# A change to a kernel

A Trainium2 kernel in Tile for eight cores. Each change is traced through the code before it is run; then its result is given, and at the end why.

## The inputs

From the reference program:

~~~python
kernel_name = 'mk_recurrent_d1_jaxref_r8_9c4b99'
~~~

The reference program's inputs, by name, type and shape, before any split over the cores:

~~~text
L0_attn_u: bfloat16 [2, 1024, 512]
L0_attn_Lambda_ri: bfloat16 [64, 2]
L0_attn_p_ri: bfloat16 [64, 2]
L0_attn_q_ri: bfloat16 [64, 2]
L0_attn_Vc_ri: bfloat16 [64, 64, 2]
L0_attn_Ct_ri: bfloat16 [1, 64, 2]
L0_attn_Bp: bfloat16 [64, 1]
L0_attn_D: bfloat16 [1]
L0_attn_log_step: bfloat16 [1]
L0_ffn_w1: bfloat16 [1376, 512]
L0_ffn_w3: bfloat16 [1376, 512]
L0_ffn_w2: bfloat16 [512, 1376]
L0_ffn_lora_A1: bfloat16 [16, 512]
L0_ffn_lora_B1: bfloat16 [1376, 16]
L0_ffn_lora_A3: bfloat16 [16, 512]
L0_ffn_lora_B3: bfloat16 [1376, 16]
L0_ffn_lora_A2: bfloat16 [16, 1376]
L0_ffn_lora_B2: bfloat16 [512, 16]
~~~

## The kernel

This version passes the check below. Parts that the changes do not touch are left out, as marked.

~~~python
import math
import ml_dtypes
import numpy as np
import concourse.bass as bass
import concourse.tile as tile
from concourse import mybir
from concourse.libnrt import (
    PhysicalAddress,
    get_dma_mask_from_physical,
    logical_to_physical_core_id,
)
F32 = mybir.dt.float32
BF16 = mybir.dt.bfloat16
ALU = mybir.AluOpType
ACTF = mybir.ActivationFunctionType
AX = mybir.AxisListType
ENG = mybir.EngineType
DIM, HID, R, NST, L = 512, 1376, 16, 64, 512
U32 = mybir.dt.uint32
SEG = 172
NWARM = 9
GROUP = [list(range(8))]
def input_shard_spec():
    return {"L0_attn_u": ("core_a", ("core_b", "hbm"), None)}
def _tables():
    l = np.arange(L)
    al = np.pi * l / L
    c, sn = np.cos(al), np.sin(al)
    c[L // 2] = 0.0
    cs = np.stack([c, sn]).reshape(2, 2, L // 2).transpose(1, 0, 2)
    cs = np.repeat(cs.reshape(2, L), 64, axis=0).astype(np.float32)
    r = np.arange(128)[:, None, None]
    u = np.arange(4)[None, ::-1, None]
    k = np.arange(4)[None, None, :]
    w = np.exp(1j * np.pi * (128 * k + r) / L) * np.exp(1j * np.pi * k * u / 2)
    w = w * np.exp(2j * np.pi * r * u / L) / L
    wre = np.stack([w.real, -w.imag], axis=-1)
    wim = np.stack([w.imag, w.real], axis=-1)
    wz = np.concatenate([wre, wim], axis=1).reshape(128, 64)
    cr = np.cos(np.pi * (128 * np.arange(4)[None, :] + np.arange(128)[:, None]) / L)
    ph = 2 * np.pi * np.arange(128)[:, None] * np.arange(128)[None, ::-1] / 128
    two = np.zeros((128, 128))
    two[0:64] = np.tile(np.eye(64), (1, 2))
    tab = np.concatenate([cr, wz, two], axis=1).astype(np.float32)
    dft = np.concatenate([np.cos(ph), -np.sin(ph)], axis=1).astype(np.float32)
    return tuple(np.ascontiguousarray(a) for a in (tab, dft, cs))
def kernel(tc: tile.TileContext, ins: dict, outs: list) -> None:
    nc = tc.nc
    V, S, G, PE = nc.vector, nc.scalar, nc.gpsimd, nc.tensor
    x_d = ins["L0_attn_u"][0]
    out_d = outs[0].rearrange("b t d -> (b t) d")
    w1, w3, w2 = ins["L0_ffn_w1"], ins["L0_ffn_w3"], ins["L0_ffn_w2"]
    eye = np.eye(128)
    tab_n, dft_n, cs_n = _tables()
    tab_d = nc.inline_tensor(tab_n, name="tab_r")
    dft_d = nc.inline_tensor(dft_n, name="tab_dft")
    cs_d = nc.inline_tensor(cs_n, name="tab_cs")
    id_d = nc.inline_tensor(
        np.concatenate([eye, eye[::-1]], axis=1).astype(ml_dtypes.bfloat16), name="tab_id"
    )
    kpad = nc.dram_tensor("kpad", [1, 128 + L], BF16)
    with (
        tc.sbuf_pool(name="keep", bufs=1) as kp,
        tc.sbuf_pool(name="work", bufs=3) as wk,
        tc.psum_pool(name="ph", bufs=2) as ph,
        tc.psum_pool(name="po", bufs=1) as po,
        tc.psum_pool(name="pt", bufs=2) as pt,
    ):
        def dap(t, off, ap):
            v = t[tuple([slice(0, 1)] + [slice(None)] * (len(t.shape) - 1))]
            return bass.AP(tensor=v.tensor, offset=v.offset + off, ap=ap)
        x = kp.tile([128, 2, DIM], BF16, name="x")
        idj = kp.tile([128, 256], BF16, name="idj")
        ident = idj[:, 0:128]
        x1 = [kp.tile([128, 8, 256], BF16, name=f"x1_{t}") for t in range(2)]
        x1.append(kp.tile([128, 4, 256], BF16, name="x1_2"))
        x3 = [kp.tile([128, 8, 256], BF16, name=f"x3_{t}") for t in range(2)]
# ... lines 78 to 86 stand in the diff
        bp = kp.tile([NST, NST], BF16, name="bp")
        ls = kp.tile([NST, 1], BF16, name="ls")
        dsk = kp.tile([1, 1], BF16, name="dsk")
        tab = kp.tile([128, 196], F32, name="tab")
        dft = kp.tile([128, 256], F32, name="dft")
        cs = kp.tile([128, L], F32, name="cs")
        def ldw(eng, xt, w, t):
            for n in range(2):
                for a2 in range(2):
                    p = 64 * n + 32 * a2
                    if t < 2:
                        src = dap(w, (2 * t + n) * DIM + 256 * a2,
                                  [[4 * DIM, 32], [SEG * DIM, 8], [1, 256]])
                    else:
# ... lines 101 to 114 stand in the diff
        zer = kp.tile([128, 1], F32, name="zer")
        wz = kp.tile([128, 512], BF16, name="wz")
        zro = kp.tile([1, 128], BF16, name="zro")
# ... lines 118 to 125 stand in the diff
        y3 = [kp.tile([128, 4, 4, 32, 2], BF16, name=f"y3_{t}") for t in range(5)]
        yr = kp.tile([128, 4, 4, 32, 2], BF16, name="yr")
        y2f = kp.tile([128, 2, 2, 17, 32, 2], BF16, name="y2f")
        y2b = kp.tile([128, 3, 17, 32], BF16, name="y2b")
        b2x = kp.tile([128, 4, 4, 32], BF16, name="b2x")
        b2T = kp.tile([128, DIM], BF16, name="b2T")
        s_sb = kp.tile([128, 2, L], BF16, name="s_sb")
        low2 = kp.tile([128, 256], BF16, name="low2")
        ops = [po.tile([128, DIM], F32, name=f"op{t}") for t in range(2)]
        order = tc.manual_schedule()
        order.__enter__()
        nc.sync.dma_start(out=x[:, 0, :], in_=x_d[0:128, :])
        S.dma_start(out=x[:, 1, :], in_=x_d[128:256, :])
        nc.sync.dma_start(out=idj[:], in_=id_d[:, :])
        V.memset(zer[:], 0.0)
# ... lines 141 to 147 stand in the diff
        for i, nm in enumerate(("L0_ffn_lora_A1", "L0_ffn_lora_A3")):
            SY.dma_start(out=aa[32 * i : 32 * i + R, :], in_=ins[nm][:, :])
        for i in range(2):
            SY.dma_start(
                out=bs[i][:].rearrange("j a n t r -> j (a n) (t r)"),
# ... lines 153 to 163 stand in the diff
        ldp(1, "p_ri")
        ldp(2, "Ct_ri")
# ... lines 166 to 194 stand in the diff
        warm(8, 512)
        mvs, rss, ves = [], [], []
        for t in range(2):
            mvs.append(wk.tile([128, 2], F32, name="mv"))
            rss.append(wk.tile([128, 1], F32, name="rs"))
            ves.append(wk.tile([128, 1], F32, name="ve"))
        def stats(t):
            st = wk.tile([128, 6], F32, name="st")
            V.bn_stats(out=st[:], in_=x[:, t, :])
            return st
        def rstd(t, st):
            V.bn_aggr(out=mvs[t][:], in_=st[:])
            V.tensor_scalar_add(out=ves[t][:], in0=mvs[t][:, 1:2], scalar1=1e-5)
            G.tensor_tensor(out=rss[t][:], in0=ves[t][:], in1=mh[:], op=ALU.pow)
        def norm(t):
            V.tensor_scalar(
                out=xn[:, t, :], in0=x[:, t, :], scalar1=mvs[t][:, 0:1], scalar2=rss[t][:],
                op0=ALU.subtract, op1=ALU.mult,
            )
        rstd(0, stats(0))
        G.dma_start(out=vc[:], in_=ins["L0_attn_Vc_ri"][:, :, :])
        st1 = stats(1)
        norm(0)
        rstd(1, st1)
        norm(1)
        def flip(y, xt):
            V.transpose(
                y[:].rearrange("p q a j e -> p q a (j e)").bitcast(U32),
                xt.bitcast(U32).rearrange("p a (i q) -> p q a i", q=4),
            )
        def fl(y, xs, u):
            flip(y[u], xs[u // 2][:, slice(u % 2, 8, 2) if u < 4 else slice(0, 4), :])
        G.dma_start(out=bp[:], in_=dap(ins["L0_attn_Bp"], 0, [[0, NST], [1, NST]]))
# ... lines 228 to 233 stand in the diff
                pool, nm = (ph, "hp") if t and h else (pt, "tp")
                tp = pool.tile([128, 4, 128], BF16, name=nm)
                tps.append(tp)
                for k in range(4):
                    for n in range(2):
# ... lines 239 to 328 stand in the diff
            tp = pt.tile([128, 4, 128], BF16, name="tp")
# ... lines 330 to 404 stand in the diff
        aps = [list(d) for d in rem.ap]
        V.transpose(
            y2b[:, 2].rearrange("p b (n s) -> p b n s", n=2),
            bass.AP(tensor=rem.tensor, offset=rem.offset, ap=aps[:2] + [[SEG, 2]] + aps[2:]),
        )
        tp = pt.tile([128, 4, 128], BF16, name="tp")
        for k in range(4):
            PE.transpose(tp[:, k, :], b2x[:, k].rearrange("p c r -> p (c r)"), ident)
        S.copy(out=b2T[:].rearrange("p (f k) -> p k f", k=4), in_=tp[:])
        def w2c(g, n):
            if g < 4:
# ... lines 416 to 463 stand in the diff
                phys = [
                    logical_to_physical_core_id(base + r, arm.node_id_4, trn_type="TRN2")
                    for r in range(8)
                ]
                masks = [get_dma_mask_from_physical(phys[r], phys[0]) for r in range(8)]
                if rank == 0:
                    cc.wait_entry_barrier(synchronizes=shared)
                    ov = out_d.rearrange("(r t p) d -> t p r d", t=2, p=128)
                    for i, (t, c0, c1) in enumerate(pieces):
                        nc.sync.dma_start(out=ov[t][:, 0, c0:c1], in_=fin[i][:])
                    for i, (t, c0, c1) in enumerate(pieces):
                        n = sum(bin(masks[r]).count("1") for r in range(1, 8))
                        cc.wait_inc(cc.sems[i], n, acquire=[res[i][:]])
# ... lines 477 to 483 stand in the diff
                        )
class S4:
    def __init__(self, nc, kp, pt, prm, vc, bp, ls, dsk, cst, tab, dft, kpad, anti):
        self.__dict__.update(
# ... lines 488 to 494 stand in the diff
        G.memset(one[:], math.e)
        par = self.par = kp.tile([NST, 27], F32, name="par")
# ... lines 497 to 510 stand in the diff
        G.tensor_tensor(out=sig, in0=one[:], in1=nls[:], op=ALU.pow)
        G.tensor_scalar(out=sig, in0=sig, scalar1=2.0, scalar2=None, op0=ALU.mult)
        G.tensor_scalar(out=par[:, 24:25], in0=pf[:, 0, 0:1], scalar1=-1.0, scalar2=None, op0=ALU.mult)
        G.tensor_copy(out=par[:, 25:26], in_=pf[:, 0, 1:2])
        G.tensor_copy(out=Q[:, :, 0], in_=T[:, :, 1])
        G.tensor_scalar(out=Q[:, :, 1], in0=T[:, :, 0], scalar1=-1.0, scalar2=None, op0=ALU.mult)
        pv = par[:, 0:12].rearrange("p (j i c) -> p j i c", j=2, i=3)
        vf = pv[:, :, 0:2, :]
        ma = kp.tile([NST, 2, 2, 2], F32, name="ma")
        mb = kp.tile([NST, 2, 2, 2], F32, name="mb")
        for m, src, c in ((ma, T, 0), (mb, Q, 1)):
            G.tensor_tensor(
                out=m[:], in0=src[:].unsqueeze(1).broadcast_to([NST, 2, 2, 2]),
                in1=pf[:, 2:4, c : c + 1].unsqueeze(3).broadcast_to([NST, 2, 2, 2]), op=ALU.mult,
            )
        G.tensor_tensor(out=vf, in0=ma[:], in1=mb[:], op=ALU.add)
        def neg(o, i):
            G.tensor_scalar(out=o, in0=i, scalar1=-1.0, scalar2=None, op0=ALU.mult)
        neg(pv[:, 0, 2, 0:1], pv[:, 0, 1, 1:2])
        G.tensor_copy(out=pv[:, 0, 2, 1:2], in_=pv[:, 0, 1, 0:1])
        G.tensor_copy(out=pv[:, 1, 2, 0:1], in_=pv[:, 1, 0, 1:2])
        neg(pv[:, 1, 2, 1:2], pv[:, 1, 0, 0:1])
        vff = par[:, 0:12].rearrange("p (a c) -> p a c", c=2)
        vef = par[:, 12:24].rearrange("p (a c) -> p a c", c=2)
        G.tensor_copy(out=vef[:, :, 0], in_=vff[:, :, 1])
        neg(vef[:, :, 1], vff[:, :, 0])
        self.dz = kp.tile([1, 4], BF16, name="dz")
        G.memset(self.dz[:], 0.0)
        G.tensor_copy(out=self.dz[:, 3:4], in_=self.dsk[:])
    def replicate(self):
        nc, kp = self.nc, self.kp
        pps = self.pt.tile([128, 27], F32, name="tp")
        nc.tensor.matmul(
            pps[:], lhsT=self.tab[0:64, 68:196], rhs=self.par[:], start=True, stop=True
        )
        self.pr2 = kp.tile([128, 27], F32, name="pr2")
        nc.scalar.copy(out=self.pr2[:], in_=pps[:])
    def grid_a(self):
        nc, kp, pr2 = self.nc, self.kp, self.pr2
        V, G, S = nc.vector, nc.gpsimd, nc.scalar
        H = L // 2
        C, Sn = self.cst[:, 0:H], self.cst[:, H:L]
        fe = self.fe = kp.tile([128, 2, H], F32, name="fe")
        sq = kp.tile([128, 2, H], F32, name="sq")
        t1 = kp.tile([128, H], F32, name="t1")
        t2 = kp.tile([128, H], F32, name="t2")
        S.mul(out=t1[:], in_=C, mul=pr2[:, 25:26])
        S.mul(out=t2[:], in_=Sn, mul=pr2[:, 26:27])
        V.tensor_tensor(out=fe[:, 1], in0=t2[:], in1=t1[:], op=ALU.subtract)
        S.mul(out=fe[:, 0], in_=C, mul=pr2[:, 24:25])
        self.sq = sq
        S.activation(out=sq[:], in_=fe[:], func=ACTF.Square)
    def grid_b(self):
        nc, kp, sq = self.nc, self.kp, self.sq
        d2 = self.d2 = kp.tile([128, L // 2], F32, name="d2")
        nc.vector.tensor_tensor(out=d2[:], in0=sq[:, 0], in1=sq[:, 1], op=ALU.add)
        nc.vector.reciprocal(out=d2[:], in_=d2[:])
    def grid_c(self):
        nc, kp = self.nc, self.kp
        H = L // 2
        ge = self.ge = kp.tile([128, 2, H], F32, name="ge")
        nc.vector.tensor_tensor(
            out=ge[:], in0=self.fe[:], in1=self.d2[:].unsqueeze(1).broadcast_to([128, 2, H]),
            op=ALU.mult,
        )
    def kernel_a(self):
        nc, kp, pt, tab = self.nc, self.kp, self.pt, self.tab
        V, G, PE, S = nc.vector, nc.gpsimd, nc.tensor, nc.scalar
        kk = self.kk = kp.tile([128, 4, 6, 2], F32, name="kk")
        for c in range(4):
            if c % 2 == 0:
                kkp = pt.tile([128, 2, 12], F32, name="tp")
            p = slice(64 * (c // 2), 64 * (c // 2) + 64)
            q = 128 * (c % 2)
            for j in range(2):
                PE.matmul(
                    kkp[:, c % 2, :], lhsT=self.ge[p, j, q : q + 128],
                    rhs=self.pr2[p, 12 * j : 12 * j + 12], start=j == 0, stop=j == 1,
                    tile_position=(64 * (c // 2), 0),
                )
            if c % 2:
                S.copy(out=kk[:, c - 1 : c + 1].rearrange("p a b c -> p a (b c)"), in_=kkp[:])
    def chain(self):
        nc, kp, tab, kk = self.nc, self.kp, self.tab, self.kk
        V = nc.vector
# ... lines 596 to 598 left out
        def bc(ap):
            return ap.unsqueeze(2).broadcast_to([128, 4, 2])
        den, dsq, rm = tl("den"), tl("dsq"), tl("rm", (128, 4))
        V.tensor_tensor(out=den[:], in0=kk[:, :, 4, :], in1=bc(cr), op=ALU.mult)
        m = tl("mm", (128, 4, 2, 2, 2))
        for i, k in enumerate((3, 5)):
            V.tensor_tensor(
                out=m[:, :, i], in0=kk[:, :, 1:3, :],
                in1=kk[:, :, k, :].unsqueeze(3).broadcast_to([128, 4, 2, 2]), op=ALU.mult,
            )
        V.tensor_scalar_add(out=den[:, :, 0], in0=den[:, :, 0], scalar1=1.0)
        p4 = tl("p4", (128, 4, 2, 2))
        V.tensor_tensor(out=p4[:], in0=m[:, :, :, 0, :], in1=m[:, :, :, 1, :], op=ALU.add)
        V.tensor_tensor(out=dsq[:], in0=den[:], in1=den[:], op=ALU.mult)
        nm = tl("nm", (128, 4, 2, 2))
        V.tensor_tensor(
            out=nm[:], in0=p4[:], in1=den[:].unsqueeze(3).broadcast_to([128, 4, 2, 2]), op=ALU.mult
        )
        V.tensor_tensor(out=rm[:], in0=dsq[:, :, 0], in1=dsq[:, :, 1], op=ALU.add)
        A = tl("at")
        V.tensor_tensor(out=A[:], in0=nm[:, :, 0], in1=nm[:, :, 1], op=ALU.add)
        V.reciprocal(out=rm[:], in_=rm[:])
        V.tensor_tensor(out=rm[:], in0=rm[:], in1=cr, op=ALU.mult)
        V.tensor_tensor(out=A[:], in0=A[:], in1=bc(rm[:]), op=ALU.mult)
        V.tensor_tensor(out=A[:], in0=kk[:, :, 0, :], in1=A[:], op=ALU.subtract)
        zp = tl("zp", (128, 8, 8))
        V.tensor_tensor(
            out=zp[:], in0=tab[:, 4:68].rearrange("p (a b) -> p a b", a=8),
            in1=A[:].rearrange("p a b -> p (a b)").unsqueeze(1).broadcast_to([128, 8, 8]),
            op=ALU.mult,
        )
        self.z = kp.tile([128, 8], F32, name="z")
        V.reduce_sum(out=self.z[:], in_=zp[:], axis=AX.X)
    def kernel_b(self):
        nc, kp, pt, tab = self.nc, self.kp, self.pt, self.tab
        V, PE, S = nc.vector, nc.tensor, nc.scalar
        z = self.z
        kps = pt.tile([128, 4], F32, name="tp")
        PE.matmul(kps[:], lhsT=self.dft[:, 0:128], rhs=z[:, 0:4], start=True, stop=False)
        PE.matmul(kps[:], lhsT=self.dft[:, 128:256], rhs=z[:, 4:8], start=False, stop=False)
        PE.matmul(kps[:], lhsT=self.anti[0:1, :], rhs=self.dz[:], start=False, stop=True)
        kbf = kp.tile([128, 4], BF16, name="kbf")
        S.copy(out=kbf[:], in_=kps[:])
        kpad = self.kpad
        nc.sync.dma_start(out=kpad[0, 0:L].rearrange("(p u) -> p u", u=4), in_=kbf[:])
        base = kpad[0:1, :]
        rd = bass.AP(tensor=base.tensor, offset=base.offset, ap=[[1, 128], [1, L]])
        self.hrev = kp.tile([128, L], BF16, name="hrev")
        nc.sync.dma_start(out=self.hrev[:], in_=rd)
~~~

## The check

Each version is built for the chip and then run in the instruction-level simulator with its race detector on. The run must end, and the outputs must be finite and agree with the reference within bounds. A version can fail by a data race, a semaphore race, a deadlock, NaN or inf, wrong values, a read of memory that it has not written, or a refusal by the build. The simulator fills memory that was never written with NaN and refuses most reads of bytes that still belong to an earlier tile. Tile gives a tile its slot at its first write; tiles of one tag take their slots in the order in which the code first writes them, while other ready work may be reordered; a deadlock over slots is found when the kernel is built. The race detector takes semaphore waits and drains, with what follows from them, as order. Queue order serves between TensorE's matmuls and transposes, except in the row-tile case below; on another engine it does not order a compute instruction's write after an earlier compute instruction's read, whatever the distance. It also counts as data races, when nothing orders them, two engines on one PSUM bank and 32-partition quadrant, reads included; two matmuls from different row tiles of one tiling mode into one bank and quadrant; and two Pool instructions in which different Q7 cores both read or both write the same 16 partitions, the cores being counted from each operand's start partition. A wait on an engine's compute instruction covers its earlier compute instructions. Most reads of SBUF or PSUM bytes last written under another tensor's name are refused, padding included.

## Change 1, to the kernel above

~~~diff
--- before.py
+++ after.py
@@ -78,9 +78,11 @@
         x3.append(kp.tile([128, 4, 256], BF16, name="x3_2"))
         xr = kp.tile([128, 4, 256], BF16, name="xr")
         x2 = kp.tile([128, 17, 348], BF16, name="x2")
-        aa = kp.tile([64, DIM], BF16, name="aa")
+        aa = kp.tile([128, DIM], BF16, name="aa")
         bs = [kp.tile([32, 4, 2, 4, R], BF16, name=f"bs{i}") for i in range(2)]
-        bb = kp.tile([32, 6, 4, 2, 2, 32], BF16, name="bb")
+        bl = [kp.tile([44, 8, R], BF16, name=f"bl{i}") for i in range(2)]
+        bb = kp.tile([32, 5, 4, 2, 2, 32], BF16, name="bb")
+        br = kp.tile([64, 8, 2, 2, 32], BF16, name="br")
         b2 = kp.tile([128, 4, R], BF16, name="b2")
         prm = kp.tile([NST, 4, 2], BF16, name="prm")
         vc = kp.tile([NST, NST, 2], BF16, name="vc")
@@ -101,14 +103,9 @@
                         src = dap(w, (SEG * n + 128) * DIM + 256 * a2,
                                   [[DIM, 32], [2 * SEG * DIM, 4], [1, 256]])
                     eng.dma_start(out=xt[p : p + 32], in_=src)
-        def late(i, n):
+        def late(i):
             G.dma_start(
-                out=bb[:, 4, :, n, i, 0:R],
-                in_=dap(ins[LB[i]], (SEG * n + 128) * R, [[R, 32], [2 * SEG * R, 4], [1, R]]),
-            )
-            G.dma_start(
-                out=bb[16 * n : 16 * n + 12, 5, :, i, i, 0:R],
-                in_=dap(ins[LB[i]], (SEG * n + 160) * R, [[R, 12], [2 * SEG * R, 4], [1, R]]),
+                out=bl[i][:], in_=dap(ins[LB[i]], 128 * R, [[R, 44], [SEG * R, 8], [1, R]])
             )
         LB = ("L0_ffn_lora_B1", "L0_ffn_lora_B3")
         mh = kp.tile([128, 1], F32, name="mh")
@@ -118,8 +115,9 @@
         xn = kp.tile([128, 2, DIM], BF16, name="xn")
         xnT = [kp.tile([128, 4, 256], BF16, name=f"xnT{i}") for i in range(2)]
         xnS = kp.tile([128, 4, 256], BF16, name="xnS")
-        low = kp.tile([128, 2, 256], BF16, name="low")
-        aT = kp.tile([128, 8, 64], BF16, name="aT")
+        low = kp.tile([128, 256], BF16, name="low")
+        lowt = kp.tile([128, 256], F32, name="lowt")
+        aT = kp.tile([128, 4, 128], BF16, name="aT")
         bT = kp.tile([128, 6, 128], BF16, name="bT")
         gT = kp.tile([128, 6, 2, 256], BF16, name="gT")
         y1 = [kp.tile([128, 4, 4, 32, 2], BF16, name=f"y1_{t}") for t in range(5)]
@@ -141,7 +139,7 @@
         V.memset(wz[:], 0.0)
         V.memset(mh[:], -0.5)
         V.memset(bb[:], 0.0)
-        G.memset(aa[:], 0.0)
+        G.memset(aa[0:64], 0.0)
         SY = nc.sync
         ldw(SY, x1[0], w1, 0)
         ldw(SY, x3[0], w3, 0)
@@ -153,11 +151,9 @@
                 in_=dap(ins[LB[i]], 0, [[4 * R, 32], [SEG * R, 8], [1, 4 * R]]),
             )
         ldw(SY, x1[1], w1, 1)
+        ldw(SY, x3[1], w3, 1)
         SY.dma_start(out=tab[:], in_=tab_d[:, :])
         SY.dma_start(out=cs[:], in_=cs_d[:, :])
-        ldw(SY, x3[1], w3, 1)
-        ldw(SY, x1[2], w1, 2)
-        ldw(SY, x3[2], w3, 2)
         def ldp(i, nm):
             G.dma_start(out=prm[:, i, :], in_=dap(ins["L0_attn_" + nm], 0, [[2, NST], [1, 2]]))
         ldp(0, "Lambda_ri")
@@ -166,29 +162,36 @@
         S.activation(out=zro[:], in_=wz[0:1, 0:128], func=ACTF.Silu)
         S.copy(out=xr[:].rearrange("p a d -> p (a d)")[:, 0:512], in_=wz[:])
         S.copy(out=xr[:].rearrange("p a d -> p (a d)")[:, 512:1024], in_=wz[:])
-        S.copy(out=low[:].rearrange("p a d -> p (a d)"), in_=wz[:])
+        S.copy(out=bT[:, 5], in_=wz[:, 0:128])
         S.copy(out=x2[:, 16, 0:348], in_=wz[:, 0:348])
         S.copy(out=x2[:, 0:16, 344:348], in_=wz[:, 0:64].rearrange("p (a d) -> p a d", d=4))
+        def ld2(a):
+            SY.dma_start(
+                out=x2[32 * a : 32 * a + 32, 0:16, 0:344],
+                in_=w2[:, 344 * a : 344 * (a + 1)].rearrange("(b j) o -> j b o", j=32),
+            )
+        ld2(0)
+        ldw(SY, x1[2], w1, 2)
+        ld2(1)
+        ldw(SY, x3[2], w3, 2)
+        ld2(2)
         for a in range(4):
             SY.dma_start(
                 out=x2[32 * a : 32 * a + R, 16, 0:344],
                 in_=ins["L0_ffn_lora_A2"][:, 344 * a : 344 * (a + 1)],
             )
-        for a in range(4):
-            SY.dma_start(
-                out=x2[32 * a : 32 * a + 32, 0:16, 0:344],
-                in_=w2[:, 344 * a : 344 * (a + 1)].rearrange("(b j) o -> j b o", j=32),
-            )
-        for i, w in enumerate((w1, w3)):
-            for a2 in range(2):
-                for n in range(2):
-                    p = 64 * i + 32 * a2 + 16 * n
-                    nc.sync.dma_start(
-                        out=xr[p : p + 12],
-                        in_=dap(w, (SEG * n + 160) * DIM + 256 * a2,
-                                [[DIM, 12], [2 * SEG * DIM, 4], [1, 256]]),
-                    )
+        ld2(3)
         SY.dma_start(out=dft[:], in_=dft_d[:, :])
+        def ldr():
+            for i, w in enumerate((w1, w3)):
+                for a2 in range(2):
+                    for n in range(2):
+                        p = 64 * i + 32 * a2 + 16 * n
+                        G.dma_start(
+                            out=xr[p : p + 12],
+                            in_=dap(w, (SEG * n + 160) * DIM + 256 * a2,
+                                    [[DIM, 12], [2 * SEG * DIM, 4], [1, 256]]),
+                        )
         def warm(k, n):
             for i in range(k):
                 PE.matmul(ops[0][:, 0:n], lhsT=wz[:, 0:128], rhs=wz[:, 0:n], start=True, stop=True)
@@ -228,6 +231,8 @@
         ldp(3, "q_ri")
         G.dma_start(out=ls[:], in_=dap(ins["L0_attn_log_step"], 0, [[0, NST], [1, 1]]))
         G.dma_start(out=dsk[:], in_=dap(ins["L0_attn_D"], 0, [[1, 1], [1, 1]]))
+        T2 = [slice(0, 128), slice(128, 256)]
+        FT = slice(0, 256)
         tps = []
         for t in range(2):
             for h in range(2):
@@ -239,90 +244,109 @@
                         PE.transpose(
                             tp[64 * n : 64 * n + 64, k, :], xn[:, t, 4 * h + k : DIM : 8], ident
                         )
-            if t == 0:
-                S.copy(out=xnT[0][:, :, 0:128], in_=tps[0][:])
-                S.copy(out=xnT[1][:, :, 0:128], in_=tps[1][:])
-                fl(y1, x1, 0)
-            else:
-                V.tensor_copy(out=xnT[0][:, :, 128:256], in_=tps[2][:])
-                V.tensor_copy(out=xnT[1][:, :, 128:256], in_=tps[3][:])
+            for h in range(2):
+                S.copy(out=xnT[h][:, :, T2[t]], in_=tps[2 * t + h][:])
+        fl(y1, x1, 0)
+        fl(y3, x3, 0)
         s4 = S4(nc, kp, pt, prm, vc, bp, ls, dsk, cs, tab, dft, kpad, idj[:, 128:256])
+        s4.vb()
+        S.copy(out=aa[64:128], in_=aa[0:64])
         for i in range(2):
             for n in range(2):
                 for h in range(2):
-                    G.tensor_copy(
+                    S.copy(
                         out=bb[:, 2 * h : 2 * h + 2, :, n, i, 0:R],
                         in_=bs[i][:, :, :, 2 * h + n].rearrange("j a v r -> j v a r"),
                     )
-        fl(y3, x3, 0)
         fl(y1, x1, 1)
         fl(y3, x3, 1)
         s4.params()
         def mk_aT():
-            ap = pt.tile([128, 8, 64], BF16, name="tp")
-            for k in range(8):
+            ap = pt.tile([128, 4, 128], BF16, name="tp")
+            for k in range(4):
                 for n in range(2):
-                    PE.transpose(ap[64 * n : 64 * n + 64, k, :], aa[:, k:DIM:8], idj[0:64, 0:64])
+                    PE.transpose(ap[64 * n : 64 * n + 64, k, :], aa[:, 4 * n + k : DIM : 8], ident)
             S.copy(out=aT[:], in_=ap[:])
-        def mk_bT(g0, g1):
+        def mk_bT():
             tp = pt.tile([128, 4, 128], BF16, name="tp")
-            for g in range(g0, g1):
+            for g in range(4):
                 for a in range(4):
                     PE.transpose(
-                        tp[:, g - g0, 32 * a : 32 * a + 32],
+                        tp[:, g, 32 * a : 32 * a + 32],
                         bb[:, g, a].rearrange("j n i r -> j (n i r)"), idj[0:32, 0:32],
                     )
-            S.copy(out=bT[:, g0:g1], in_=tp[:, 0 : g1 - g0])
+            S.copy(out=bT[:, 0:4], in_=tp[:])
+        def mk_bT2():
+            tp = pt.tile([128, 2, 128], BF16, name="tp")
+            for a in range(4):
+                PE.transpose(
+                    tp[:, 0, 32 * a : 32 * a + 32],
+                    bb[:, 4, a].rearrange("j n i r -> j (n i r)"), idj[0:32, 0:32],
+                )
+            for m in range(8):
+                PE.transpose(
+                    tp[:, 1, 16 * m : 16 * m + 12],
+                    br[32:44, m].rearrange("j n i r -> j (n i r)"), idj[32:44, 32:44],
+                )
+            S.copy(out=bT[:, 4], in_=tp[:, 0])
+            S.copy(
+                out=bT[:, 5].rearrange("p (m j) -> p m j", j=16)[:, :, 0:12],
+                in_=tp[:, 1].rearrange("p (m j) -> p m j", j=16)[:, :, 0:12],
+            )
         def mk_low():
-            for n in range(2):
-                lp = pt.tile([128, 256], F32, name="tp")
-                q = slice(64 * n, 64 * n + 64)
-                for k in range(8):
+            lps = [pt.tile([128, 256], F32, name="tp") for _ in range(2)]
+            for k in range(4):
+                for n in range(2):
+                    q = slice(64 * n, 64 * n + 64)
                     PE.matmul(
-                        lp[q, :], lhsT=aT[q, k, :], rhs=xnT[k // 4][q, k % 4, :], start=k == 0, stop=k == 7,
-                        tile_position=(64 * n, 64 * n),
+                        lps[n][:], lhsT=aT[q, k, :], rhs=xnT[n][q, k, :], start=k == 0, stop=k == 3,
+                        tile_position=(64 * n, 0),
                     )
-                for i in range(2):
-                    p = slice(64 * n + 32 * i, 64 * n + 32 * i + R)
-                    S.mul(out=low[p, i, :], in_=lp[p, :], mul=2.0)
-        def main(hp, y, i):
+            S.mul(out=lowt[:], in_=lps[0][:], mul=2.0)
+            return lambda: V.scalar_tensor_tensor(
+                out=low[:], in0=lps[1][:], scalar=2.0, in1=lowt[:], op0=ALU.mult, op1=ALU.add
+            )
+        def main(hp, y, i, ts=FT, st=None):
+            st = i == 0 if st is None else st
             for k in range(8):
                 for n in range(2):
                     q = slice(64 * n, 64 * n + 64)
                     PE.matmul(
-                        hp[:, n, i, :], lhsT=y[q, k // 2, :, :, k % 2].rearrange("p a j -> p (a j)"),
-                        rhs=xnT[k // 4][q, k % 4, :], start=k == 0 and i == 0, stop=False, tile_position=(64 * n, 0),
+                        hp[:, n, i, ts], lhsT=y[q, k // 2, :, :, k % 2].rearrange("p a j -> p (a j)"),
+                        rhs=xnT[k // 4][q, k % 4, ts], start=k == 0 and st, stop=False, tile_position=(64 * n, 0),
                         skip_group_check=True,
                     )
-        def lora(hp, g, n, i, m):
-            p = slice(64 * n, 64 * n + 64)
+        def lora(hp, g, n, i, m, ts):
+            p0 = 64 * n + 32 * i
+            p = slice(p0, p0 + R)
             PE.matmul(
-                hp[:, n, m, :], lhsT=bT[p, g, :], rhs=low[p, i, :], start=False, stop=True,
-                tile_position=(64 * n, 0), skip_group_check=True,
-            )
-        def acts(hp, u):
+                hp[:, n, m, ts], lhsT=bT[p, g, :], rhs=low[p, ts], start=False, stop=True,
+                tile_position=(p0, 0), skip_group_check=True,
+            )
+        def acts(hp, u, ts, e):
             sg = wk.tile([128, 2, 256], BF16, name="sg")
             h3 = wk.tile([128, 2, 256], BF16, name="h3")
             if u < 5:
-                S.activation(out=sg[:], in_=hp[:, :, 0, :], func=ACTF.Silu)
-                S.copy(out=h3[:], in_=hp[:, :, 1, :])
-                e = V
-                return lambda: e.tensor_tensor(out=gT[:, u], in0=h3[:], in1=sg[:], op=ALU.mult)
-            S.activation(out=sg[:, 0], in_=hp[:, 0, 0, :], func=ACTF.Silu)
+                S.activation(out=sg[:, :, ts], in_=hp[:, :, 0, ts], func=ACTF.Silu)
+                S.copy(out=h3[:, :, ts], in_=hp[:, :, 1, ts])
+                return lambda: e.tensor_tensor(
+                    out=gT[:, u, :, ts], in0=h3[:, :, ts], in1=sg[:, :, ts], op=ALU.mult
+                )
+            S.activation(out=sg[:, 0, ts], in_=hp[:, 0, 0, ts], func=ACTF.Silu)
             return lambda: V.tensor_tensor(
-                out=gT[:, 5, 0], in0=hp[:, 1, 0, :], in1=sg[:, 0], op=ALU.mult
+                out=gT[:, 5, 0, ts], in0=hp[:, 1, 0, ts], in1=sg[:, 0, ts], op=ALU.mult
             )
         hps = {}
-        def loras(u):
+        def loras(u, ts=FT, e=V):
             hp = hps[u]
             if u < 5:
                 for i in range(2):
                     for n in range(2):
-                        lora(hp, u, n, i, i)
+                        lora(hp, u, n, i, i, ts)
             else:
                 for n in range(2):
-                    lora(hp, u, n, n, 0)
-            return acts(hp, u)
+                    lora(hp, u, n, n, 0, ts)
+            return acts(hp, u, ts, e)
         def new(u):
             hps[u] = ph.tile([128, 2, 2, 256], F32, name="hp")
         def xns(t):
@@ -330,75 +354,93 @@
             for k in range(4):
                 PE.transpose(tp[:, k, :], xn[:, t, 128 * k : 128 * k + 128], ident)
             S.copy(out=xnS[:, :, t * 128 : (t + 1) * 128], in_=tp[:])
+        xf = x2[:].bitcast(U32)
+        def flip2(v, k):
+            V.transpose(
+                y2f[:, v, k].rearrange("p b j e -> p b (j e)").bitcast(U32),
+                xf[:, :, 86 * v + k : 86 * v + k + 64 : 2],
+            )
+        def unit(u, t):
+            new(u)
+            if u < 5:
+                main(hps[u], y1[u], 0, T2[t])
+                main(hps[u], y3[u], 1, T2[t])
+            else:
+                main(hps[u], yr, 0, T2[t])
+            return loras(u, T2[t])
         new(0)
-        main(hps[0], y1[0], 0)
+        main(hps[0], y1[0], 0, T2[0])
+        main(hps[0], y3[0], 1, T2[0])
+        main(hps[0], y1[0], 0, T2[1], False)
+        main(hps[0], y3[0], 1, T2[1])
         mk_aT()
-        main(hps[0], y3[0], 1)
-        mk_low()
-        mk_bT(0, 4)
+        mk_bT()
+        mlow = mk_low()
         fl(y1, x1, 2)
+        mlow()
         fl(y1, x1, 3)
         new(1)
         main(hps[1], y1[1], 0)
         m0 = loras(0)
+        main(hps[1], y3[1], 1)
+        fl(y3, x3, 2)
         s4.replicate()
-        main(hps[1], y3[1], 1)
         m1 = loras(1)
         s4.grid_a()
+        m0()
+        fl(y3, x3, 3)
+        s4.grid_b()
+        m1()
+        fl(y1, x1, 4)
         G.dma_start(out=kpad[0:1, L : L + 128], in_=zro[:])
         for i in range(2):
-            for n in range(2):
-                late(i, n)
+            late(i)
+        G.memset(br[:], 0.0)
+        G.memset(b2x[:], 0.0)
         G.dma_start(out=b2[:], in_=ins["L0_ffn_lora_B2"].rearrange("(p k) r -> p k r", k=4))
-        G.memset(b2x[:], 0.0)
+        ldr()
+        for i in range(2):
+            G.tensor_copy(
+                out=bb[:, 4, :, :, i, 0:R], in_=bl[i][0:32].rearrange("j (a n) r -> j a n r", n=2)
+            )
+            G.tensor_copy(out=br[32:44, :, i, i, 0:R], in_=bl[i][32:44])
         G.tensor_scalar(
             out=b2x[:, :, :, 0:R], in0=b2[:].unsqueeze(2).broadcast_to([128, 4, 4, R]),
             scalar1=2.0, scalar2=None, op0=ALU.mult,
         )
-        fl(y3, x3, 2)
-        fl(y3, x3, 3)
-        m0()
-        s4.grid_b()
-        fl(y1, x1, 4)
         new(2)
         main(hps[2], y1[2], 0)
         xns(0)
         main(hps[2], y3[2], 1)
         m2 = loras(2)
         s4.grid_c()
-        m1()
+        m2()
         fl(y3, x3, 4)
-        s4.kernel_a()
         new(3)
         main(hps[3], y1[3], 0)
         xns(1)
         main(hps[3], y3[3], 1)
         m3 = loras(3)
+        s4.kernel_a()
+        m3()
         s4.chain()
-        m2()
+        mk_bT2()
+        m40 = unit(4, 0)
+        s4.kernel_b()
         xf = x2[:].bitcast(U32)
         def flip2(v, k):
             V.transpose(
                 y2f[:, v, k].rearrange("p b j e -> p b (j e)").bitcast(U32),
                 xf[:, :, 86 * v + k : 86 * v + k + 64 : 2],
             )
+        m40()
         flip2(0, 0)
-        new(4)
-        main(hps[4], y1[4], 0)
-        s4.kernel_b()
-        mk_bT(4, 6)
-        main(hps[4], y3[4], 1)
-        m4 = loras(4)
         flip2(1, 0)
-        m3()
         flip(yr, xr[:])
-        new(5)
-        main(hps[5], yr, 0)
-        m5 = loras(5)
         flip2(0, 1)
-        m4()
+        m50 = unit(5, 0)
         flip2(1, 1)
-        m5()
+        m50()
         for n in range(2):
             V.transpose(y2b[:, n], x2[:, :, SEG * n + 128 : SEG * n + 160])
         rem = x2[:, :, 160:176]
@@ -416,48 +458,62 @@
                 return y2f[:, g % 2, g // 2, :, :, n]
             return y2b[:, n if g == 4 else 2]
         chunks = [(g, n) for g in range(5) for n in range(2)] + [(5, 0)]
-        pieces = [(0, 0, 512), (1, 0, 256), (1, 256, 512)]
+        pieces = [(0, 0, 512), (1, 0, 256), (1, 256, 384), (1, 384, 512)]
         fin = [kp.tile([128, c1 - c0], BF16, name=f"fin{i}") for i, (t, c0, c1) in enumerate(pieces)]
+        def conv(t):
+            spt = pt.tile([128, L], F32, name="tp")
+            for m in range(4):
+                PE.matmul(
+                    spt[:, 128 * m :], lhsT=xnS[:, m, T2[t]],
+                    rhs=s4.hrev[:, L - 1 : 128 * m - 1 if m else None : -1],
+                    start=m == 0, stop=m == 3, skip_group_check=True,
+                )
+            S.copy(out=s_sb[:, t, :], in_=spt[:])
+        def down_low(t):
+            l2 = pt.tile([128, 128], F32, name="tp")
+            for i, (g, n) in enumerate(chunks):
+                q = 32 * (i % 4)
+                PE.matmul(
+                    l2[q : q + 32, :], lhsT=w2c(g, n)[:, 16, :], rhs=gT[:, g, n, T2[t]],
+                    start=i < 4, stop=i > 6, tile_position=(0, q),
+                )
+            V.tensor_copy(out=low2[:, T2[t]], in_=l2[:])
         def down(pc):
             t, c0, c1 = pieces[pc]
-            ts = slice(t * 128, (t + 1) * 128)
             op = ops[t][:, c0:c1]
             for i, (g, n) in enumerate(chunks):
                 PE.matmul(
-                    op, lhsT=gT[:, g, n, ts], rhs=w2c(g, n)[:, c0 // 32 : c1 // 32, :],
+                    op, lhsT=gT[:, g, n, T2[t]], rhs=w2c(g, n)[:, c0 // 32 : c1 // 32, :],
                     start=i == 0, stop=False,
                 )
-            if pc == 0:
-                l2 = pt.tile([128, 256], F32, name="tp")
-                for i, (g, n) in enumerate(chunks):
-                    q = 32 * (i % 4)
-                    PE.matmul(
-                        l2[q : q + 32, :], lhsT=w2c(g, n)[:, 16, :], rhs=gT[:, g, n],
-                        start=i < 4, stop=i > 6, tile_position=(0, q),
-                    )
-                V.tensor_copy(out=low2[:], in_=l2[:])
-            if pc < 2:
-                spt = pt.tile([128, L], F32, name="tp")
-                for m in range(4):
-                    PE.matmul(
-                        spt[:, 128 * m :], lhsT=xnS[:, m, ts],
-                        rhs=s4.hrev[:, L - 1 : 128 * m - 1 if m else None : -1],
-                        start=m == 0, stop=m == 3, skip_group_check=True,
-                    )
-                S.copy(out=s_sb[:, t, :], in_=spt[:])
-            PE.matmul(op, lhsT=low2[:, ts], rhs=b2T[:, c0:c1], start=False, stop=True)
+            if c0 == 0 and t == 0:
+                down_low(t)
+                conv(t)
+            PE.matmul(op, lhsT=low2[:, T2[t]], rhs=b2T[:, c0:c1], start=False, stop=True)
             sg2 = wk.tile([128, DIM], BF16, name="sg2")
             n = c1 - c0
             S.activation(out=sg2[:, 0:n], in_=op, func=ACTF.Silu)
             pr = wk.tile([128, DIM], BF16, name="pr")
-            V.tensor_tensor(out=pr[:, 0:n], in0=sg2[:, 0:n], in1=s_sb[:, t, c0:c1], op=ALU.mult)
-            V.tensor_tensor(out=fin[pc][:], in0=pr[:, 0:n], in1=x[:, t, c0:c1], op=ALU.add)
-        for pc in range(len(pieces)):
-            down(pc)
+            def tail():
+                V.tensor_tensor(
+                    out=pr[:, 0:n], in0=sg2[:, 0:n], in1=s_sb[:, t, c0:c1], op=ALU.mult
+                )
+                V.tensor_tensor(out=fin[pc][:], in0=pr[:, 0:n], in1=x[:, t, c0:c1], op=ALU.add)
+            return tail
+        tail = down(0)
+        m41 = unit(4, 1)
+        m41()
+        m51 = unit(5, 1)
+        tail()
+        m51()
+        conv(1)
+        down_low(1)
+        for pc in range(1, len(pieces)):
+            down(pc)()
         order.__exit__(None, None, None)
         res = [kp.tile([128, 8, c1 - c0], BF16, name=f"res{i}") for i, (t, c0, c1) in enumerate(pieces)]
         shared = [r[:] for r in res]
-        with tc.collective(replica_groups=GROUP, shared_outs=shared, sems=3) as cc:
+        with tc.collective(replica_groups=GROUP, shared_outs=shared, sems=len(pieces)) as cc:
             for arm in tc.SwitchCoreId([ENG.Pool, ENG.SP]):
                 rank = arm.logical % 8
                 base = arm.logical - rank
@@ -477,7 +533,7 @@
                         nc.sync.dma_start(out=ov[t][:, 1:8, c0:c1], in_=res[i][:, 1:8, :])
                 else:
                     pa = PhysicalAddress.from_phys(phys[0], node_id=arm.node_id_4)
-                    for i in range(3):
+                    for i in range(len(pieces)):
                         cc.remote_dma(
                             res[i][:, rank, :], fin[i][:], remote_sem=cc.sems[i],
                             pid=pa.pnc, routing_id=pa.rid, dma_engine_mask=masks[rank],
@@ -488,7 +544,17 @@
             nc=nc, kp=kp, pt=pt, prm=prm, vc=vc, bp=bp, ls=ls, dsk=dsk, cst=cst, tab=tab,
             dft=dft, kpad=kpad, anti=anti,
         )
+    def vb(self):
+        nc, kp = self.nc, self.kp
+        T = self.T = kp.tile([NST, 2, 2], F32, name="s4T")
+        vb = kp.tile([NST, 2, NST], F32, name="vb")
+        nc.gpsimd.tensor_tensor(
+            out=vb[:], in0=self.vc[:].rearrange("p m c -> p c m"),
+            in1=self.bp[:].unsqueeze(1).broadcast_to([NST, 2, NST]), op=ALU.mult,
+        )
+        self.red = lambda: nc.vector.reduce_sum(out=T[:, 0, :], in_=vb[:], axis=AX.X)
     def params(self):
+        self.red()
         nc, kp = self.nc, self.kp
         V, G, S = nc.vector, nc.gpsimd, nc.scalar
         one = kp.tile([NST, 1], F32, name="c_e")
@@ -497,14 +563,8 @@
         nls = kp.tile([NST, 1], F32, name="nls")
         sig = par[:, 26:27]
         pf = kp.tile([NST, 4, 2], F32, name="pf")
-        T = kp.tile([NST, 2, 2], F32, name="s4T")
+        T = self.T
         Q = kp.tile([NST, 2, 2], F32, name="s4Q")
-        vb = kp.tile([NST, 2, NST], F32, name="vb")
-        G.tensor_tensor(
-            out=vb[:], in0=self.vc[:].rearrange("p m c -> p c m"),
-            in1=self.bp[:].unsqueeze(1).broadcast_to([NST, 2, NST]), op=ALU.mult,
-        )
-        V.reduce_sum(out=T[:, 0, :], in_=vb[:], axis=AX.X)
         G.tensor_copy(out=pf[:], in_=self.prm[:])
         G.tensor_copy(out=T[:, 1, :], in_=pf[:, 1, :])
         G.tensor_scalar(out=nls[:], in0=self.ls[:], scalar1=-1.0, scalar2=None, op0=ALU.mult)
~~~

### Trace

1. The diff in order, without judgement.
 - `aa` grows to 128 partitions. New: `bl` [44,8,16] x2, `br` [64,8,2,2,32]; `bb` shrinks from 6 groups to 5.
 - `late(i)` loads `bl`. `low` becomes [128,256], `lowt` F32 is new, `aT` is [128,4,128].
 - Loads move on SY; `xr` loads move to G in `ldr`; the zero fill of `low` becomes one of `bT[:, 5]`.
 - xnT copies all go to S; `s4.vb` is split from `params`; the `bb` copies go to S.
 - `mk_aT`, `mk_bT`, `mk_bT2`, `mk_low`, `main`, `lora`, `acts`, `loras` are rewritten (tags tp, hp, sg, h3).
 - The main order changes; `unit(u, t)` handles groups 4 and 5 one token half at a time.
 - `down` is split into `conv`, `down_low` and tails; `pieces` has four entries, `sems=len(pieces)`.

2. `aa`: is each byte written before `mk_aT` reads 128 rows? `G.memset(aa[0:64], 0.0)`, the two DMAs into rows 0-15 and 32-47, then `S.copy(out=aa[64:128], in_=aa[0:64])`. All 128 rows carry bytes under the name `aa`. Closed.

3. `mk_low` indices. `aT[64n.., k]` transposes `aa[:, 4 * n + k : DIM : 8]`, so row j holds feature 4n+k+8j. `xnT[n][q, k]` holds feature 4h+k+8j with h=n, replicated on both 64-row halves. Eight pairs (k, n) cover 512 features once. Output row 0-15 is A1, 32-47 is A3, 64-79 and 96-111 the duplicates.

4. `mk_low` banks: row tile 0 writes `lps[0]`, row tile 64 writes `lps[1]`. Each is its own tile of tag "tp", and two live tiles never share a bank. Both slots are released by `S.mul` on `lps[0]` and the vector instruction on `lps[1]`. That instruction has one PSUM tensor, `lps[1]`, and `lowt` from SBUF, which is legal under the Trainium skill's PSUM page. `mlow()` precedes `s4.replicate()`, the next taker of a "tp" slot. No cycle.

5. `main` in halves for group 0: the `y1` pass on `T2[0]` starts with `start` at k=0 on both n, which clears the bits of bank n. The `y3` pass on `T2[0]` lands in clear columns and overwrites. The `T2[1]` passes have st False and also land in clear columns. Bank n only receives row tile 64n here. Sums are right.

6. `lora` is the rewritten access into the same banks. Before, `p = slice(64 * n, 64 * n + 64)` with `tile_position=(64 * n, 0)`: one 64-row tile for each bank n, both values of i included. Now `p0 = 64 * n + 32 * i`, `p = slice(p0, p0 + R)` and `tile_position=(p0, 0)`, with K=16, so a 32-row tile. A tile at row 32 cannot be a 64-row one. Where do the outputs land? `hp` is [128,2,2,256] F32: n steps 512 fp32, which is 2 KiB, so bank n; m steps 1 KiB inside that bank.
 First trips of `loras(0)`: (i=0,n=0) row tile 0 to bank 0 columns 0-255; (i=0,n=1) row tile 64 to bank 1; (i=1,n=0) row tile 32 to bank 0 columns 256-511; (i=1,n=1) row tile 96 to bank 1.
 So row tiles 0 and 32 write bank 0 on all four quadrants, and row tiles 64 and 96 write bank 1.

7. Does anything order those two? Between them stands one matmul into bank 1, and no instruction of another engine reads `hp` before the third lora. Matmuls from different row groups may run at once, and the Trainium skill's PSUM page says different row tiles cannot access one bank at the same time and that software must synchronise them. Disjoint columns do not help, since the collision is by bank and quadrant. Tile leaves two TensorE writes from different row tiles in queue order only, and the check says queue order does not serve across row tiles. `skip_group_check=True` touches the accumulation group check, not order. The question stays open to the failure: a conflict for each of groups 0 to 4.

8. Group 5: `lora(hp, u, n, n, 0, ts)` gives p0 = 0 to bank 0 and p0 = 96 to bank 1. One lora row tile for each bank, and the 64-row tiles of `main` are of another tiling mode; this case is clean.

9. `mk_bT2`: `tp` [128,2,128] BF16 is one bank. Four transposes read `bb[:, 4, a]` on rows 0-31 (row tile 0), then eight read `br[32:44, m]` with K=12 on row tile 32. All write 128 output partitions of that bank. No wait lies between the last of the first and the first of the second unless the `br` wait happens to cover it, and that wait is on Pool, not on TensorE. The same hazard a second time. Pair rule: 12 elements is even and 16m starts on a 4-byte boundary, so the addresses are right.

10. Pool on `br`: `G.memset(br[:], 0.0)` has core 2 write partitions 32-47, while `G.tensor_copy(out=br[32:44, ...])` counts cores from partition 32, so core 0 writes them. Whether Tile puts a wait there is not shown; this is at most another fault of the same class.

11. `bT[:, 5]` was zeroed by S, so the gaps of the 16-column blocks are written. `lora` reads only 16 rows of `bT` and `low`, all written. No NaN from there.

12. Slots of "hp": group 2 needs `m0` done, group 3 `m1`, unit(4,0) `m2`, unit(5,0) `m3`, unit(4,1) `m40()`, unit(5,1) `m50()`. Every one is issued before. `gT` columns `T2[1]` of groups 4 and 5 are written before `down_low(1)`. No deadlock.

13. Collective: four `pieces`, four `fin`, four `res`, `sems=len(pieces)`, and the sender loop runs over `range(len(pieces))`. The counts agree.

14. Weighing: arithmetic, slots and semaphores hold up. Step 7 is present on every schedule, because the two loras stand back to back on TensorE with nothing between them but another row tile; step 9 comes later in the order. The forecast is that the race detector reports two matmuls from different row tiles in one PSUM bank, first in `loras(0)`.

Verdict before the run: it fails with a data race (chance of passing: 6 in 100).

### Result

The version failed with a data race.

~~~text
concourse.bass_interp.WorkerRaceCondition: Worker process crashed during simulation: 1 (exit code 1), 2 (exit code 1), 3 (exit code 1), 4 (exit code 1), 5 (exit code 1), 6 (exit code 1), 7 (exit code 1), 8 (exit code 1)
Worker 1 raised bass_rust.PsumBankConflict: PSUM bank conflict (core 0): PE WRITE(hp_342) and the earlier PE WRITE(hp_342) both use PSUM bank 2, partitions 0-31, and nothing orders them: the earlier instruction is PE instruction #306 and engine PE is only synchronized with PE instructions through #272. PSUM collision: two Tensor Engine matmuls from different row tiles (stationary operands at SBUF partitions 0 and 32, tiling mode 32x128) write the same PSUM bank quadrant (partitions 0-127 and 0-127) without ordering. The PE array runs different row tiles of one tiling mode concurrently; on trn2 [cut]
Prior Instruction I-466 :  PE Matmult wait:S[DVE_88]>=19 out=[dt.float32@hp_342_set:[[1024, 128], [1, 256]]] in=[dt.bfloat16@low_143_set:[[256, 16], [1, 256]], dt.bfloat16@bT_146_set:[[768, 16], [1, 128]]] start_tensor_calc=False stop_tensor_calc=True tile_size=(32, 128) tile_position=(0, 0) ldweights=False  layer=timed_kernel
Current Instruction I-468 :  PE Matmult out=[dt.float32@hp_342_set+256:[[1024, 128], [1, 256]]] in=[dt.bfloat16@low_143_set+8192:[[256, 16], [1, 256]], dt.bfloat16@bT_146_set+24576:[[768, 16], [1, 128]]] start_tensor_calc=False stop_tensor_calc=True tile_size=(32, 128) tile_position=(32, 0) ldweights=False  layer=timed_kernel
Prior Instruction Traceback:
File "kernel.py", line 384, in kernel
m0 = loras(0)
File "kernel.py", line 345, in loras
lora(hp, u, n, i, i, ts)
File "kernel.py", line 322, in lora
PE.matmul(
~~~

## Trying a fix

Steps 6 and 7 found it: I-466 and I-468 are `loras(0)` at n=0, i=0 and i=1, row tiles 0 and 32 in PSUM bank 2. The patch restores 64-row loras over zero-separated `low` planes, splits `mk_bT2`'s bank of step 9, and aligns step 10's memset.

~~~diff
--- before.py
+++ after.py
@@ -116,5 +116,5 @@
         xnT = [kp.tile([128, 4, 256], BF16, name=f"xnT{i}") for i in range(2)]
         xnS = kp.tile([128, 4, 256], BF16, name="xnS")
-        low = kp.tile([128, 256], BF16, name="low")
+        low = kp.tile([128, 2, 256], BF16, name="low")
         lowt = kp.tile([128, 256], F32, name="lowt")
         aT = kp.tile([128, 4, 128], BF16, name="aT")
@@ -163,4 +163,5 @@
         S.copy(out=xr[:].rearrange("p a d -> p (a d)")[:, 0:512], in_=wz[:])
         S.copy(out=xr[:].rearrange("p a d -> p (a d)")[:, 512:1024], in_=wz[:])
+        S.copy(out=low[:].rearrange("p a d -> p (a d)"), in_=wz[:])
         S.copy(out=bT[:, 5], in_=wz[:, 0:128])
         S.copy(out=x2[:, 16, 0:348], in_=wz[:, 0:348])
@@ -278,19 +279,20 @@
             S.copy(out=bT[:, 0:4], in_=tp[:])
         def mk_bT2():
-            tp = pt.tile([128, 2, 128], BF16, name="tp")
+            tb = pt.tile([128, 128], BF16, name="tp")
+            tr = pt.tile([128, 128], BF16, name="tp")
             for a in range(4):
                 PE.transpose(
-                    tp[:, 0, 32 * a : 32 * a + 32],
+                    tb[:, 32 * a : 32 * a + 32],
                     bb[:, 4, a].rearrange("j n i r -> j (n i r)"), idj[0:32, 0:32],
                 )
             for m in range(8):
                 PE.transpose(
-                    tp[:, 1, 16 * m : 16 * m + 12],
+                    tr[:, 16 * m : 16 * m + 12],
                     br[32:44, m].rearrange("j n i r -> j (n i r)"), idj[32:44, 32:44],
                 )
-            S.copy(out=bT[:, 4], in_=tp[:, 0])
+            S.copy(out=bT[:, 4], in_=tb[:])
             S.copy(
                 out=bT[:, 5].rearrange("p (m j) -> p m j", j=16)[:, :, 0:12],
-                in_=tp[:, 1].rearrange("p (m j) -> p m j", j=16)[:, :, 0:12],
+                in_=tr[:].rearrange("p (m j) -> p m j", j=16)[:, :, 0:12],
             )
         def mk_low():
@@ -304,7 +306,13 @@
                     )
             S.mul(out=lowt[:], in_=lps[0][:], mul=2.0)
-            return lambda: V.scalar_tensor_tensor(
-                out=low[:], in0=lps[1][:], scalar=2.0, in1=lowt[:], op0=ALU.mult, op1=ALU.add
-            )
+            def fold():
+                for n in range(2):
+                    for i in range(2):
+                        p = slice(64 * n + 32 * i, 64 * n + 32 * i + R)
+                        V.scalar_tensor_tensor(
+                            out=low[p, i, :], in0=lps[1][p, :], scalar=2.0, in1=lowt[p, :],
+                            op0=ALU.mult, op1=ALU.add,
+                        )
+            return fold
         def main(hp, y, i, ts=FT, st=None):
             st = i == 0 if st is None else st
@@ -318,9 +326,8 @@
                     )
         def lora(hp, g, n, i, m, ts):
-            p0 = 64 * n + 32 * i
-            p = slice(p0, p0 + R)
+            p = slice(64 * n, 64 * n + 64)
             PE.matmul(
-                hp[:, n, m, ts], lhsT=bT[p, g, :], rhs=low[p, ts], start=False, stop=True,
-                tile_position=(p0, 0), skip_group_check=True,
+                hp[:, n, m, ts], lhsT=bT[p, g, :], rhs=low[p, i, ts], start=False, stop=True,
+                tile_position=(64 * n, 0), skip_group_check=True,
             )
         def acts(hp, u, ts, e):
@@ -396,5 +403,5 @@
         for i in range(2):
             late(i)
-        G.memset(br[:], 0.0)
+        G.memset(br[32:44], 0.0)
         G.memset(b2x[:], 0.0)
         G.dma_start(out=b2[:], in_=ins["L0_ffn_lora_B2"].rearrange("(p k) r -> p k r", k=4))
~~~

Bank n of `hp` then receives only row tile 64n, and zeros in each `low` plane cancel the other LoRA rows. `mk_bT2` holds two "tp" tiles, within the two slots, and both are copied out before `kernel_b` takes one. `low` grows by 512 bytes per partition. The remaining risk is a fault in the reordered token halves or in the four-piece collective that the early stop hid. Chance of passing: 84 in 100.

The patched version passed the check.

The pass confirms 64-row loras on one row tile per bank; the patched version was not run on a chip. The patch cures the fault and adds no order to the loras. It gives up their 16-row contraction and the single vector fold, now four instructions, and `low` has two planes again. The `mk_bT2` split and the narrowed `br` memset were not tested alone.

## Why change 1 failed

The rule, stated by the check and by the Trainium skill's PSUM page, is that queue order does not separate different row tiles of one tiling mode writing one bank and quadrant. Before the change, each bank of `hp` met one row tile, and the zeros in the two planes of `low` kept the LoRA halves apart.

A chip would be harmed: the page measured such writes raising error 1004 from 4 fp32 columns up, and each lora of `loras(0)` writes 256.

The trace in hindsight. The forecast before the run was right. Steps 6 and 7 decided it, naming the very pair in `loras(0)`.

Step 12 is false in "group 2 needs `m0` done, group 3 `m1`, unit(4,0) `m2`, unit(5,0) `m3`, unit(4,1) `m40()`". For u < 5 the last readers of `hp` are the `S.activation` and `S.copy` inside `acts`; the returned lambdas read only `h3` and `sg`. Only group 5's lambda reads `hp`, so the `m50` part holds.

Step 9's second conflict, in `mk_bT2`, was never reached by a run. The patched version does not have it: `tb` and `tr` are separate live tiles, so separate banks.

Step 10's doubt stays open. The patched version clears only `br[32:44]`, so core 0 does both the clearing and the later copies, and its pass does not show whether Tile ordered the original memset before them.

To carry over. When a change narrows the rows of small matmuls, recompute each one's row tile and PSUM bank: two row tiles of one tiling mode writing one bank and quadrant need an order beyond the TensorE queue, even at disjoint columns.
